# A change to a kernel

A Trainium2 kernel in raw Bass. Each change is traced through the code before it is run; then its result is given, and at the end why.

## The reference

~~~python
import numpy as np
import jax
import jax.numpy as jnp
def _softmax(x, axis=-1):
    return jax.nn.softmax(x, axis=axis)
def _gelu(x):
    return jax.nn.gelu(x, approximate=True)
def _silu(x):
    return jax.nn.silu(x)
def _sigmoid(x):
    return jax.nn.sigmoid(x)
def _layernorm(x, axis=-1, eps=1e-05):
    m = jnp.mean(x, axis=axis, keepdims=True)
    v = jnp.var(x, axis=axis, keepdims=True)
    return (x - m) / jnp.sqrt(v + eps)
def _scatter_add(tgt, idx, src, axis=0):
    return tgt.at[idx].add(src)
def _segment_sum(src, seg, n):
    return jax.ops.segment_sum(src, seg, n)
kernel_name = 'mk_flamingo_gated_d1_seqx_r4_a04bdc'
def setup_inputs(seed: int=0):
    np.random.seed(seed)
    _w = jnp.asarray
    def _rec_inputs():
        import jax
        import jax.numpy as jnp
        _rk = jax.random.key(seed)
        x = -0.0002928 + 1 * jax.random.normal(jax.random.fold_in(_rk, 1), (16, 512, 256), jnp.float32)
        _lenS = 512 - jax.random.randint(jax.random.fold_in(_rk, 7), (16,), 0, max(1, 512 // 4) + 1, jnp.int32)
        _lenS2 = 1601 - jax.random.randint(jax.random.fold_in(_rk, 8), (16,), 0, max(1, 1601 // 4) + 1, jnp.int32)
        _ctx_1024P = jax.random.normal(jax.random.fold_in(_rk, 11), (16, 16, 256), jnp.float32)
        _ctx_1024c = jax.random.dirichlet(jax.random.fold_in(_rk, 511), 0.3 * jnp.ones((16,), jnp.float32), (16, 1601))
        _ctx_1024t = jnp.einsum('bsk,bkd->bsd', _ctx_1024c, _ctx_1024P)
        _ctx_1024t = _ctx_1024t * jax.lax.rsqrt(jnp.mean(jnp.square(_ctx_1024t)) + 1e-12) * 0.953939
        ctx_1024 = -0.000292821 + 1.00034 * (_ctx_1024t + 0.3 * jax.random.normal(jax.random.fold_in(_rk, 611), (16, 1601, 256), jnp.float32))
        _g = jax.random.normal(jax.random.fold_in(_rk, 9001), (2, 1), jnp.float32)
        _g = jnp.sign(_g) * jnp.maximum(jnp.abs(_g), 1.0) + (_g == 0) * 1.0
        g_xattn = _g[0]
        g_ffn = _g[1]
        return (x, ctx_1024, g_xattn, g_ffn)
    x, ctx_1024, g_xattn, g_ffn = _rec_inputs()
    def _L0_xattn_setup():
        import jax, jax.numpy as jnp
        import numpy as np
        HIDDEN = 256
        HEADS = 16
        HEAD_DIM = HIDDEN // HEADS
        SCALE = 1.0 / np.sqrt(HEAD_DIM).astype(np.float32)
        key = jax.random.key(seed)
        ks = jax.random.split(key, 8)
        b, t = (2, 512)
        x = jax.random.normal(ks[0], (b, t, HIDDEN), dtype=jnp.float32)
        context = x
        s = 0.02
        Wq = jax.random.normal(ks[1], (HIDDEN, HIDDEN), dtype=jnp.float32) * s
        Wk = jax.random.normal(ks[2], (HIDDEN, HIDDEN), dtype=jnp.float32) * s
        Wv = jax.random.normal(ks[3], (HIDDEN, HIDDEN), dtype=jnp.float32) * s
        Wo = jax.random.normal(ks[4], (HIDDEN, HIDDEN), dtype=jnp.float32) * s
        bo = jnp.zeros((HIDDEN,), dtype=jnp.float32)
        return {'x': x, 'context': context, 'Wq': Wq, 'Wk': Wk, 'Wv': Wv, 'Wo': Wo, 'bo': bo}
    _L0_xattn_all = _L0_xattn_setup()
    _L0_xattn_in = {k: v for k, v in _L0_xattn_all.items() if k in ('Wq', 'Wk', 'Wv', 'Wo', 'bo')}
    del _L0_xattn_all
    def _L0_ffn_setup():
        import jax, jax.numpy as jnp
        import numpy as np
        CAPACITY = 2
        B, S, D, E, I = (4, 1024, 256, 8, 1024)
        key = jax.random.key(seed)
        k0, k1, k2, k3, k4 = jax.random.split(key, 5)
        x = jax.random.normal(k0, (B, S, D), dtype=jnp.float32)
        gate_w = jax.random.normal(k1, (E, D), dtype=jnp.float32) * 0.006
        w_gate = jax.random.normal(k2, (E, I, D), dtype=jnp.float32) * (1.0 / np.sqrt(D))
        w_up = jax.random.normal(k3, (E, I, D), dtype=jnp.float32) * (1.0 / np.sqrt(D))
        w_down = jax.random.normal(k4, (E, D, I), dtype=jnp.float32) * (1.0 / np.sqrt(I))
        return {'x': x, 'gate_w': gate_w, 'w_gate': w_gate, 'w_up': w_up, 'w_down': w_down}
    _L0_ffn_all = _L0_ffn_setup()
    _L0_ffn_in = {k: v for k, v in _L0_ffn_all.items() if k in ('gate_w', 'w_gate', 'w_up', 'w_down')}
    del _L0_ffn_all
    return {'x': x, 'ctx_1024': ctx_1024, 'g_xattn': g_xattn, 'g_ffn': g_ffn, 'L0_xattn_Wq': _L0_xattn_in['Wq'], 'L0_xattn_Wk': _L0_xattn_in['Wk'], 'L0_xattn_Wv': _L0_xattn_in['Wv'], 'L0_xattn_Wo': _L0_xattn_in['Wo'], 'L0_xattn_bo': _L0_xattn_in['bo'], 'L0_ffn_gate_w': _L0_ffn_in['gate_w'], 'L0_ffn_w_gate': _L0_ffn_in['w_gate'], 'L0_ffn_w_up': _L0_ffn_in['w_up'], 'L0_ffn_w_down': _L0_ffn_in['w_down']}
def reference(x, ctx_1024, g_xattn, g_ffn, L0_xattn_Wq, L0_xattn_Wk, L0_xattn_Wv, L0_xattn_Wo, L0_xattn_bo, L0_ffn_gate_w, L0_ffn_w_gate, L0_ffn_w_up, L0_ffn_w_down):
    import jax
    import jax.numpy as jnp
    def _L0_xattn_ref(x, context, Wq, Wk, Wv, Wo, bo):
        import jax, jax.numpy as jnp
        import numpy as np
        HIDDEN = 256
        HEADS = 16
        HEAD_DIM = HIDDEN // HEADS
        SCALE = 1.0 / np.sqrt(HEAD_DIM).astype(np.float32)
        b, t, c = x.shape
        kv_t = context.shape[1]
        q = x @ Wq.T
        k = context @ Wk.T
        v = context @ Wv.T
        q = q.reshape(b, t, HEADS, HEAD_DIM).transpose(0, 2, 1, 3)
        k = k.reshape(b, kv_t, HEADS, HEAD_DIM).transpose(0, 2, 1, 3)
        v = v.reshape(b, kv_t, HEADS, HEAD_DIM).transpose(0, 2, 1, 3)
        scores = jnp.einsum('bhqd,bhkd->bhqk', q, k) * SCALE
        causal = jnp.tril(jnp.ones((t, kv_t), dtype=bool))
        scores = jnp.where(causal[None, None, :, :], scores, -jnp.inf)
        probs = jax.nn.softmax(scores, axis=-1)
        y = jnp.einsum('bhqk,bhkd->bhqd', probs, v)
        y = y.transpose(0, 2, 1, 3).reshape(b, t, c)
        return y @ Wo.T + bo
    def _L0_ffn_ref(x, gate_w, w_gate, w_up, w_down):
        import jax, jax.numpy as jnp
        import numpy as np
        CAPACITY = 2
        B, S, D = x.shape
        E = gate_w.shape[0]
        k = S // E * CAPACITY
        logits = jnp.einsum('bsd,ed->bse', x, gate_w)
        affinity = jax.nn.softmax(logits, axis=-1)
        affinity = jnp.transpose(affinity, (0, 2, 1))
        gating, idx = jax.lax.top_k(affinity, k)
        bidx = jnp.arange(B)[:, None, None]
        x_in = x[bidx, idx]
        h = jax.nn.silu(jnp.einsum('bekd,eid->beki', x_in, w_gate)) * jnp.einsum('bekd,eid->beki', x_in, w_up)
        x_e = jnp.einsum('beki,edi->bekd', h, w_down)
        out = jnp.zeros_like(x).at[bidx, idx].add(gating[..., None] * x_e)
        return out
    x = x + jnp.tanh(g_xattn[0]) * _L0_xattn_ref(_layernorm(x, axis=-1), ctx_1024, L0_xattn_Wq, L0_xattn_Wk, L0_xattn_Wv, L0_xattn_Wo, L0_xattn_bo)
    x = x + jnp.tanh(g_ffn[0]) * _L0_ffn_ref(_layernorm(x, axis=-1), L0_ffn_gate_w, L0_ffn_w_gate, L0_ffn_w_up, L0_ffn_w_down)
    return x
_drawn_inputs = setup_inputs
def setup_inputs(seed=0):
    import zlib
    import numpy as np
    out = dict(_drawn_inputs(seed))
    spreads = {'L0_xattn_bo': (0.0, 0.1)}
    factors = {'L0_xattn_Wq': 8.0, 'L0_xattn_Wk': 8.0}
    for name, (base, spread) in spreads.items():
        noise = np.random.default_rng([zlib.crc32(name.encode()), seed]).standard_normal(out[name].shape)
        drawn = base * np.exp(spread * noise) if base else spread * noise
        out[name] = jnp.asarray(drawn.astype(out[name].dtype))
    for name, factor in factors.items():
        out[name] = (out[name] * factor).astype(out[name].dtype)
    return out
~~~

## The kernel

This version passes the check below. Parts that the changes do not touch are left out, as marked.

~~~python
from contextlib import ExitStack
import concourse.bass as bass
from concourse import mybir
ALU = mybir.AluOpType
ACT = mybir.ActivationFunctionType
AX = mybir.AxisListType
F32 = mybir.dt.float32
BF16 = mybir.dt.bfloat16
U32 = mybir.dt.uint32
P = 128
BATCH = 16
T = 512
D = 256
HEADS = 16
HD = D // HEADS
NT = T // P
NH2 = D // P
GROUPS = 4
GH = HEADS // GROUPS
EXPERTS = 8
SLOTS = T // EXPERTS * 2
INNER = 1024
EPS = 1e-5
NEG = -1e30
PRODUCTS = [(c, rw, rs) for c in range(NH2) for rw, rs in ((0, 0), (0, 1), (1, 0))]
STACK = 6 * HD
ROWS = STACK + 2
MAX_UNITS = [(0, 0, 4), (1, 0, 2), (1, 2, 2)] + [(i, h, 1) for i in (2, 3) for h in range(GH)]
NMAX = len(MAX_UNITS)
SC_UNITS = []
# ... lines 31 to 36 stand in the diff
POFF = [0, 512, 1024, 896]
PALL = sum(PWIDTH)
def starts_job(p):
    return p[0] in JOBS_A_BATCH and (len(p) < 4 or p[3] == 0)
def steps(body):
    b = body
    order = []
    extra = {
        0: {0: [("pv", b - 1, 1, 0), ("ln1+", b + 1, 0)], 1: [("yt", b - 1, 0), ("pv", b - 1, 1, 1)],
            2: [("yt+", b - 1, 0), ("yb", b - 2, 1)],
            3: [("pv", b - 1, 1, 2), ("mrow", b - 1, 3), ("yb+", b - 2, 1)],
            4: [("mt+", b - 1, 3), ("mt", b - 1, 3)],
            5: [("pv", b - 1, 1, 3), ("o+", b - 2, 0), ("o", b - 2, 0, 0), ("o", b - 2, 0, 1), ("ln1+", b + 1, 1)],
            6: [("pv+", b - 1, 1)],
            7: [("o", b - 2, 1, 0), ("o", b - 2, 1, 1), ("o+", b - 2, 1), ("tx", b + 1, 0), ("tx+", b + 1, 0)],
            9: [("tx", b + 1, 1), ("tx+", b + 1, 1)], 10: [("yt", b - 1, 1), ("stack", b, 2)]},
        1: {1: [("mt", b, 0)], 2: [("yt+", b - 1, 1)],
            3: [("pv", b - 1, 2, 0), ("mt+", b, 0), ("ln2", b - 2, 0)],
# ... lines 55 to 67 left out
        3: {0: [("kstore", b + 1)], 1: [("mt", b, 2)],
            2: [("mrow", b, 2), ("mt+", b, 2), ("yt", b - 1, 3), ("yt+", b - 1, 3)], 3: [("ll+", b - 2)],
            4: [("pv", b, 0, 0), ("ll", b - 2), ("v", b + 1, 0, 0), ("v", b + 1, 0, 1), ("v+", b + 1, 0)],
            5: [("ln1", b + 2, 0)], 6: [("stack", b + 1, 0), ("lt", b - 2), ("lt+", b - 2), ("pv", b, 0, 1)],
            8: [("v+", b + 1, 1), ("v", b + 1, 1, 0), ("pv", b, 0, 2), ("v", b + 1, 1, 1)],
            9: [("stack", b + 1, 1)], 10: [("pv+", b, 0), ("pv", b, 0, 3), ("save", b - 2), ("ln1", b + 2, 1)]},
    }
    for g in range(GROUPS):
        sc = (b, g - 2) if g >= 2 else (b - 1, g + 2)
        for k in range(NMAX):
            order.append(("max", b, g, k))
            if k < NSC:
                order.append(("sc", *sc, k))
# ... lines 81 to 86 left out
def count(b, per, k):
    return b * per + k
def wait(eng, s, value):
    if not isinstance(value, int) or value > 0:
        eng.wait_ge(s, value)
def wait_apart(eng, s, value, passed):
    wait(eng, s, value)
    if not isinstance(value, int):
        eng.sem_inc(passed, 1)
def flamingo(nc, x, ctx_kv, g_xattn, g_ffn, wq, wk, wv, wo, bo, gate_w, w_gate, w_up, w_down, out):
    with ExitStack() as stack:
        def sem(name):
            return stack.enter_context(nc.semaphore(name))
        def sb(ctx, name, shape, dt):
            return ctx.enter_context(nc.sbuf_tensor(name, shape, dt))
        bank = [stack.enter_context(nc.psum_tensor(f"bank{i}", [P, 512], F32)) for i in range(8)]
        max_bank, sc_bank, pv_bank, job_bank = bank[0:2], bank[2:5], bank[5], bank[6:8]
        q_dram = nc.dram_tensor("q_parts", [BATCH, 3, GROUPS, HD * GH, T], BF16, kind="Internal").ap()
        k_dram = nc.dram_tensor("k_parts", [BATCH, 3, GROUPS, HD * GH, T], BF16, kind="Internal").ap()
        tok_dram = nc.dram_tensor("tokens", [BATCH * T, 2 * D], BF16, kind="Internal").ap()
        ident = sb(stack, "ident", [P, P], F32)
        identb = sb(stack, "identb", [P, P], BF16)
        aff = sb(stack, "aff", [P, NT, EXPERTS * BATCH], F32)
        tanh_g = sb(stack, "tanh_g", [P, 2], F32)
        passed = {n: sem(f"passed_{n}") for n in ("dve", "pool", "sp")}
        with ExitStack() as ctx:
            attention(nc, ctx, stack, sb, sem, locals())
        with ExitStack() as ctx:
            experts(nc, ctx, sb, sem, locals())
def attention(nc, ctx, stack, sb, sem, g):
    x, ctx_kv, out = g["x"], g["ctx_kv"], g["out"]
    ident, identb, aff, tanh_g, passed = g["ident"], g["identb"], g["aff"], g["tanh_g"], g["passed"]
# ... lines 119 to 125 stand in the diff
    bias = sb(ctx, "bias", [P, D], F32)
    minus_half = sb(ctx, "minus_half", [P, NT], F32)
    x_t = sb(ctx, "x_t", [P, NT, D], F32)
    ctx_t = sb(ctx, "ctx_t", [P, NT, D], F32)
    res_t = sb(ctx, "res_t", [P, NT, D], F32)
    xn = sb(ctx, "xn", [P, NT, D], F32)
    xT = sb(ctx, "xT", [P, 2, NH2, T], BF16)
    cT = sb(ctx, "cT", [P, 2, NH2, T], BF16)
    parts = {"q": sb(ctx, "q_sb", [P, 3, NH2, T], BF16), "k": sb(ctx, "k_sb", [P, 3, NH2, T], BF16)}
    rest = sb(ctx, "rest", [P, 2, T], F32)
    qs = sb(ctx, "qs", [ROWS, GROUPS, GH, T], BF16)
    ks = sb(ctx, "ks", [ROWS, GROUPS, GH, T], BF16)
    prob = sb(ctx, "prob", [P, 2, GH, PALL], F32)
    v_new = sb(ctx, "v_new", [P, NT, D], F32)
    v_aug = sb(ctx, "v_aug", [P, NT, HEADS, 32], F32)
    mx = sb(ctx, "mx", [P, 2, GH, NT], F32)
    m_parts = sb(ctx, "m_sb", [GH * NT, 2, P], BF16)
    yT = sb(ctx, "yT", [P, T], F32)
    rden = sb(ctx, "rden", [P, NT, GH, 1], F32)
    yq = sb(ctx, "yq", [P, NT, D], F32)
    ynT = sb(ctx, "ynT", [P, 2, NH2, T], BF16)
    x1 = sb(ctx, "x1", [P, NT, D], F32)
    xn2 = sb(ctx, "xn2", [P, NT, D], F32)
    tok = sb(ctx, "tok", [P, NT, 2 * D], BF16)
    xn2T = sb(ctx, "xn2T", [P, NH2, T], F32)
    stats = {n: sb(ctx, f"{n}_stats", [P, NT, 6], F32) for n in ("ln1", "ln2")}
    mean_var = {n: sb(ctx, f"{n}_mv", [P, NT, 2], F32) for n in ("ln1", "ln2")}
    var_eps = {n: sb(ctx, f"{n}_ve", [P, NT], F32) for n in ("ln1", "ln2")}
    rstd = {n: sb(ctx, f"{n}_rstd", [P, NT], F32) for n in ("ln1", "ln2")}
    lmax = sb(ctx, "lmax", [P, NT, 1], F32)
    logit = sb(ctx, "logit", [P, NT, EXPERTS], F32)
    lexp = sb(ctx, "lexp", [P, NT, EXPERTS], F32)
    lsum = sb(ctx, "lsum", [P, NT, 1], F32)
    lrec = sb(ctx, "lrec", [P, NT, 1], F32)
    w_raw = {n: sb(ctx, f"{n}_raw", [P, NH2, D], F32) for n in ("wq", "wk", "wv", "wo")}
    gw_raw = sb(ctx, "gw_raw", [EXPERTS, D], F32)
    gates = sb(ctx, "gates", [P, 2], F32)
    bo_rep = sb(ctx, "bo_rep", [P, D], F32)
    w_loaded = {n: sem(f"{n}_loaded") for n in ("wq", "wk", "wv", "wo", "gate_w")}
# ... lines 165 to 171 stand in the diff
            dst = dst.rearrange("p (g d h) -> p g h d", g=2, h=GH)
            src = src.rearrange("p (g h d) -> p g h d", g=2, h=GH)
        return dst, src
    x_loaded, ctx_loaded, res_loaded = sem("x_loaded"), sem("ctx_loaded"), sem("res_loaded")
    stack_loaded = [sem(f"stack_loaded{i}") for i in range(GROUPS)]
    mrow_loaded = [sem(f"mrow_loaded{i}") for i in range(GROUPS)]
    stored = {n: sem(f"{n}_stored") for n in ("q", "k")}
    x1_stored, tok_stored = sem("x1_stored"), sem("tok_stored")
    filled = {n: sem(f"{n}_filled") for n in JOBS_A_BATCH}
    read = {n: sem(f"{n}_read") for n in JOBS_A_BATCH}
# ... lines 182 to 188 stand in the diff
    ln_aggr = {n: sem(f"{n}_aggr_done") for n in ("ln1", "ln2")}
    ln_var = {n: sem(f"{n}_var_done") for n in ("ln1", "ln2")}
    ln_rstd = {n: sem(f"{n}_rstd_done") for n in ("ln1", "ln2")}
    ln_done = {n: sem(f"{n}_done") for n in ("ln1", "ln2")}
    tok_hi, tok_lo = sem("tok_hi"), sem("tok_lo")
    lmax_done, lexp_done, lsum_done, lrec_done, aff_done = (
        sem(n) for n in ("lmax_done", "lexp_done", "lsum_done", "lrec_done", "aff_done"))
    def rounds(eng, body):
        for b in (-1, 0, 1, 2):
            for p in steps(b):
                body(b, p)
        with eng.Fori(3, BATCH - 2) as b:
            for p in steps(b):
                body(b, p)
        for b in range(BATCH - 2, BATCH + 2):
            for p in steps(b):
                body(b, p)
    def free_bank(pe, b, p):
        mine = JOB_BANK[key(p)]
        jobs = [q for q in steps(b) if starts_job(q) and JOB_BANK[key(q)] == mine]
        at = [key(q) for q in jobs].index(key(p))
        if at:
            q = jobs[at - 1]
# ... lines 212 to 217 left out
    with nc.Block() as block:
        @block.sync
        def _(sp):
            def hold(s, value):
                wait_apart(sp, s, value, passed["sp"])
            def load(b):
                hold(ln_done["ln1"], count(b, NT, 0))
                sp.dma_start(x_t[:, :, :], x[b].rearrange("(i p) d -> p i d", p=P)).then_inc(x_loaded, 16)
                hold(filled["tc"], count(b, NH2, 0))
                sp.dma_start(ctx_t[:, :, :], ctx_kv[b][0:T, :].rearrange("(i p) d -> p i d", p=P)).then_inc(ctx_loaded, 16)
            def piece(body, p):
# ... lines 229 to 234 left out
                elif kind in ("qstore", "kstore"):
# ... lines 236 to 238 left out
                    for t in range(NH2):
                        dst = dram[:, 2 * t:2 * t + 2, :, :].rearrange("r g c t -> (g c) r t")
                        sp.dma_start(dst, parts[n][:, :, t, :]).then_inc(stored[n], 16)
                elif kind == "stack":
# ... lines 243 to 245 left out
                    hold(sc_filled, count(b, GROUPS * NSC, (gr + 1 - GROUPS) * NSC))
                    at = 0
                    for r in (3, 2, 1):
                        for i in range(r):
                            rows = slice(at + i * HD, at + (i + 1) * HD)
                            src = q_dram[b][i, gr].rearrange("(d h) t -> d (h t)", h=GH)
                            sp.dma_start(qs[rows, gr, :, :].rearrange("p h t -> p (h t)"), src)\
                                .then_inc(stack_loaded[gr], 16)
                            src = k_dram[b][3 - r, gr].rearrange("(d h) t -> d (h t)", h=GH)
                            sp.dma_start(ks[rows, gr, :, :].rearrange("p h t -> p (h t)"), src)\
                                .then_inc(stack_loaded[gr], 16)
                        at += r * HD
                elif kind == "mrow":
                    gr = p[2]
                    n = count(b, GROUPS, gr)
                    hold(read["mt"], n + 1)
                    hold(sc_filled, count(b, GROUPS * NSC, (gr + 1 - GROUPS) * NSC))
                    for r in range(2):
                        dst = qs[STACK + r:STACK + r + 1, gr, :, :].rearrange("p h (i q) -> p (h i) q", i=NT)
                        sp.dma_start(dst, m_parts[:, r, :]).then_inc(mrow_loaded[gr], 16)
                elif kind == "save":
# ... lines 267 to 269 left out
                    if isinstance(b, int):
                        dst = tok_dram[b * T:(b + 1) * T, :]
                    else:
                        dst = tok_dram[bass.ts(b, T), :]
                    sp.dma_start(dst.rearrange("(i p) d -> p i d", p=P), tok[:, :, :]).then_inc(tok_stored, 16)
# ... lines 275 to 281 left out
            sp.dma_start(bo_rep[:, :], g["bo"].partition_broadcast(P)).then_inc(gates_loaded, 16)
            sp.dma_start(gates[:, 0:1], g["g_xattn"].partition_broadcast(P)).then_inc(gates_loaded, 16)
            sp.dma_start(gates[:, 1:2], g["g_ffn"].partition_broadcast(P)).then_inc(gates_loaded, 16)
# ... lines 285 to 287 left out
        @block.tensor
        def _(pe):
            pe.wait_ge(consts, CONSTS)
            for n, (name, o) in enumerate(order):
                pe.wait_ge(w_loaded[name], 16)
                if n >= 2:
                    pe.wait_ge(evac, n - 1)
                for i in range(NH2):
                    last = nc.tensor.transpose(job_bank[n % 2][:, i * P:(i + 1) * P],
                                               w_raw[name][:, o, i * P:(i + 1) * P], ident[:, :])
                last.then_inc(turned, 1)
            n = len(order)
            pe.wait_ge(w_loaded["gate_w"], 16)
            pe.wait_ge(evac, n - 1)
            for i in range(NH2):
                last = nc.tensor.transpose(job_bank[n % 2][:, i * EXPERTS:(i + 1) * EXPERTS],
                                           gw_raw[:, i * P:(i + 1) * P], ident[0:EXPERTS, 0:EXPERTS])
            last.then_inc(turned, 1)
            pe.wait_ge(evac, n + 1)
            pe.wait_ge(cast, 2)
            def piece(body, p):
# ... lines 309 to 313 left out
                if kind == "max":
                    gr, k = p[2], p[3]
                    i, h0, nh = MAX_UNITS[k]
                    n = count(b, GROUPS * NMAX, gr * NMAX + k)
                    if k == 0:
                        wait(pe, stack_loaded[gr], count(b, 192, 192))
                    wait(pe, max_read, n - 1)
                    w = P * (i + 1)
                    dst = max_bank[(gr * NMAX + k) % 2]
                    for h in range(nh):
                        nc.tensor.matmul(dst[:, h * w:(h + 1) * w], qs[0:STACK, gr, h0 + h, i * P:(i + 1) * P],
                                         ks[0:STACK, gr, h0 + h, 0:w], start=True, stop=False)
                        last = nc.tensor.matmul(dst[:, h * w + w - P:(h + 1) * w], identb[:, :], mask_qk[:, :],
                                                start=False, stop=True)
                    last.then_inc(max_filled, 1)
                elif kind == "sc":
                    gr, k = p[2], p[3]
                    h0, nh, tiles = SC_UNITS[k]
                    if k == 0:
                        wait(pe, mrow_loaded[gr], count(b, 32, 32))
                    wait(pe, exp_done, count(b, GROUPS * NSC, gr * NSC + SC_BEFORE[k] + 1))
                    at = 0
# ... lines 336 to 352 stand in the diff
                        last = nc.tensor.matmul(pv_bank[32 * h:32 * h + 32, j * P:T], v_aug[:, j, gr * GH + h, :],
                                                prob[:, gr % 2, h, POFF[j]:POFF[j] + PWIDTH[j]],
                                                start=(j == 0), stop=(j == NT - 1))
                    if j == NT - 1:
                        last.then_inc(pv_filled, 1)
                elif kind == "mt":
                    gr = p[2]
                    wait(pe, max_read, count(b, GROUPS * NMAX, (gr + 1) * NMAX))
                    nc.tensor.transpose(to[0:GH * NT, 0:P], mx[:, gr % 2, :, :].rearrange("p h i -> p (h i)"),
                                        ident[:, :]).then_inc(filled[kind], 1)
                elif kind == "yt":
                    wait(pe, pv_read, count(b, GROUPS, p[2] + 1))
                    for i in range(NT):
                        last = nc.tensor.transpose(to[:, i * P:(i + 1) * P], yT[:, i * P:(i + 1) * P], ident[:, :])
                    last.then_inc(filled[kind], 1)
                elif kind in ("yb", "tx", "tc", "xt"):
                    half = p[2]
                    src = {"yb": yq, "tx": xn, "tc": ctx_t, "xt": xn2}[kind]
                    if kind == "yb":
                        wait(pe, read["yt"], count(b, GROUPS, 2 * half + 2))
                    elif kind == "tx":
                        wait(pe, ln_done["ln1"], count(b, NT, NT))
# ... lines 375 to 378 left out
                    for i in range(NT):
                        last = nc.tensor.transpose(to[:, i * P:(i + 1) * P], src[:, i, half * P:(half + 1) * P],
                                                   ident[:, :])
                    last.then_inc(filled[kind], 1)
                elif kind in ("q", "k"):
# ... lines 384 to 387 left out
                    for n in range(3 * p[3], 3 * p[3] + 3):
                        c, rw, rs = PRODUCTS[n]
                        last = nc.tensor.matmul(to[:, :], wT["w" + kind][:, rw, c, t * P:(t + 1) * P],
                                                src[:, rs, c, :], start=(n == 0), stop=(n == len(PRODUCTS) - 1))
                    if p[3] == 1:
                        last.then_inc(filled[kind], 1)
                elif kind in ("v", "o"):
# ... lines 395 to 398 left out
                    for n, (c, rw, rs) in enumerate(PRODUCTS):
                        last = nc.tensor.matmul(to[:, i2 * D:(i2 + 1) * D], src[:, rs, c, i * P:(i + 1) * P],
                                                wT["w" + kind][:, rw, c, :], start=(n == 0),
                                                stop=(n == len(PRODUCTS) - 1))
                    if p[3] == 1:
                        last.then_inc(filled[kind], 1)
                elif kind == "ll":
                    wait(pe, read["xt"], count(b, 2, 2))
                    for c in range(NH2):
                        for i in range(NT):
                            last = nc.tensor.matmul(to[32 * i:32 * i + 32, 0:P], gwT[:, c, :],
                                                    xn2T[:, c, i * P:(i + 1) * P],
                                                    start=(c == 0), stop=(c == NH2 - 1))
                    last.then_inc(filled[kind], 1)
# ... lines 413 to 416 left out
        @block.scalar
        def _(act):
            act.wait_ge(gates_loaded, 48)
            nc.scalar.activation(tanh_g[:, :], gates[:, :], ACT.Tanh).then_inc(tanh_done, 1)
            for n, (name, o) in enumerate(order):
                act.wait_ge(turned, n + 1)
                for i in range(NH2):
                    dst, src = turned_weights(name, o, i, 0, job_bank[n % 2])
                    last = nc.scalar.activation(dst, src, ACT.Copy)
                last.then_inc(hi_taken, 1)
            n = len(order)
            act.wait_ge(turned, n + 1)
            act.wait_ge(evac, n)
            nc.scalar.activation(gwT[:, :, 0:EXPERTS], job_bank[n % 2][:, 0:NH2 * EXPERTS].rearrange(
                "p (i c) -> p i c", i=NH2), ACT.Copy).then_inc(evac, 1)
            def piece(body, p):
# ... lines 433 to 436 left out
                if kind == "sc":
                    gr, k = p[2], p[3]
                    h0, nh, tiles = SC_UNITS[k]
                    n = count(b, GROUPS, gr)
                    if k == 0:
                        wait(act, pv_filled, n - 1)
                    wait(act, sc_filled, n * NSC + k + 1)
                    w = sum(PWIDTH[j] for j in tiles)
                    nc.scalar.activation(prob[:, gr % 2, h0:h0 + nh, POFF[tiles[0]]:POFF[tiles[0]] + w],
                                         sc_bank[SC_BANK[k]][:, 0:nh * w].rearrange("p (h w) -> p h w", h=nh),
                                         ACT.Exp, scale=float(HD) ** -0.5).then_inc(exp_done, 1)
                elif kind == "pv+":
                    n = count(b, GROUPS, p[2])
# ... lines 450 to 452 left out
                elif kind == "mt+":
                    n = count(b, GROUPS, p[2])
                    wait(act, filled["mt"], n + 1)
                    wait(act, mrow_loaded[p[2] - 1], count(b, 32, 32 if p[2] else 0))
                    nc.scalar.activation(m_parts[:, 0, :], src[0:GH * NT, 0:P], ACT.Copy, scale=-1.0)\
                        .then_inc(hi_done["mt"], 1)
                elif kind in ("tx+", "tc+", "yb+", "xt+"):
                    half = p[2]
                    dst, user, per = {"tx": (xT, "q", 2), "tc": (cT, "v", 2), "yb": (ynT, "o", 2),
# ... lines 462 to 464 left out
                    if job == "xt":
                        nc.scalar.activation(dst[:, half, :], src[:, :], ACT.Copy).then_inc(read[job], 1)
                    else:
                        nc.scalar.activation(dst[:, 0, half, :], src[:, :], ACT.Copy).then_inc(hi_done[job], 1)
# ... lines 469 to 487 left out
        @block.vector
        def _(dve):
            def norm_stats(n, src, b, half):
# ... lines 491 to 494 left out
                wait_apart(dve, ln_stats[n], count(b, NT, NT), passed["dve"])
# ... lines 496 to 498 left out
                wait(dve, ln_rstd[n], count(b, 1, 0))
                nc.vector.tensor_scalar_add(var_eps[n][:, :], mean_var[n][:, :, 1], EPS).then_inc(ln_var[n], 1)
            def norm_apply(n, dst, src, b, half):
                wait(dve, ln_rstd[n], count(b, 1, 1))
                for i in (2 * half, 2 * half + 1):
                    nc.vector.tensor_scalar(dst[:, i, :], src[:, i, :], mean_var[n][:, i, 0:1],
                                            rstd[n][:, i:i + 1], ALU.subtract, ALU.mult).then_inc(ln_done[n], 1)
            def piece(body, p):
# ... lines 507 to 510 left out
                if kind == "max":
                    gr, k = p[2], p[3]
                    i, h0, nh = MAX_UNITS[k]
                    w = P * (i + 1)
                    if k == 0:
                        wait(dve, filled["mt"], count(b, GROUPS, gr - 1))
                    wait(dve, max_filled, count(b, GROUPS * NMAX, gr * NMAX + k + 1))
                    nc.vector.tensor_reduce(mx[:, gr % 2, h0:h0 + nh, i], max_bank[(gr * NMAX + k) % 2][
                        :, 0:nh * w].rearrange("p (h w) -> p h w", h=nh), AX.X, ALU.max).then_inc(max_read, 1)
                elif kind == "mt+":
                    wait(dve, hi_done["mt"], count(b, GROUPS, p[2] + 1))
                    nc.vector.scalar_tensor_tensor(m_parts[:, 1, :], src[0:GH * NT, 0:P], -1.0, m_parts[:, 0, :],
                                                   ALU.mult, ALU.subtract).then_inc(read["mt"], 1)
                elif kind in ("tx+", "tc+", "yb+"):
                    half = p[2]
                    dst = {"tx": xT, "tc": cT, "yb": ynT}[job]
                    wait(dve, hi_done[job], count(b, 2, half + 1))
                    nc.vector.tensor_tensor(dst[:, 1, half, :], src[:, :], dst[:, 0, half, :], ALU.subtract)\
# ... lines 529 to 536 left out
                elif kind == "yt+":
                    gr = p[2]
                    n = count(b, GROUPS, gr + 1)
                    wait(dve, filled["yt"], n)
                    view = src[:, :].rearrange("p (i h c) -> p i h c", i=NT, h=GH)
# ... lines 542 to 544 left out
                    nc.vector.tensor_tensor(
                        yq[:, :, gr * GH * HD:(gr + 1) * GH * HD].rearrange("p i (h d) -> p i h d", h=GH),
                        view[:, :, :, 0:HD], rden[:, :, :, :].broadcast_to([P, NT, GH, HD]), ALU.mult)\
# ... lines 548 to 558 left out
                elif kind == "ln1":
                    wait(dve, x_loaded, count(b, 16, 16))
                    norm_stats("ln1", x_t, b, p[2])
                elif kind == "ln1+":
                    wait(dve, filled["tx"], count(b, 2, 0))
                    norm_apply("ln1", xn, x_t, b, p[2])
# ... lines 565 to 571 left out
                elif kind == "vaug":
                    wait(dve, pv_filled, count(b, GROUPS, 0))
                    wait(dve, read["v"], count(b, 2, 2))
                    nc.vector.tensor_copy(v_aug[:, :, :, 0:HD],
                                          v_new[:, :, :].rearrange("p i (h d) -> p i h d", h=HEADS))\
                        .then_inc(vaug_done, 1)
                elif kind == "lt+":
                    wait(dve, filled["lt"], count(b, 1, 1))
                    view = src[:, 0:P].rearrange("p (i e) -> p i e", i=NT)[:, :, 0:EXPERTS]
                    nc.vector.tensor_reduce(lmax[:, :, 0], view, AX.X, ALU.max).then_inc(lmax_done, 1)
                    wait(dve, lmax_done, count(b, 1, 1))
                    wait(dve, lexp_done, count(b, 1, 0))
                    nc.vector.tensor_tensor(logit[:, :, :], view, lmax[:, :, :].broadcast_to([P, NT, EXPERTS]),
                                            ALU.subtract).then_inc(read["lt"], 1)
                    wait(dve, lexp_done, count(b, 1, 1))
                    nc.vector.tensor_reduce(lsum[:, :, 0], lexp[:, :, :], AX.X, ALU.add).then_inc(lsum_done, 1)
                    wait(dve, lsum_done, count(b, 1, 1))
                    nc.vector.reciprocal(lrec[:, :, :], lsum[:, :, :]).then_inc(lrec_done, 1)
                    wait(dve, lrec_done, count(b, 1, 1))
                    dst = aff[:, :, :].rearrange("p i (e b) -> p i e b", b=BATCH)
                    dst = dst[:, :, :, b:b + 1] if isinstance(b, int) else dst[:, :, :, bass.ds(b, 1)]
                    nc.vector.tensor_tensor(dst.rearrange("p i e o -> p i (e o)"), lexp[:, :, :],
                                            lrec[:, :, :].broadcast_to([P, NT, EXPERTS]),
                                            ALU.mult).then_inc(aff_done, 1)
            nc.vector.memset(ks[STACK:ROWS, :, :, :], 1.0).then_inc(cast, 1)
            dve.wait_ge(consts, CONSTS)
            nc.vector.tensor_copy(identb[:, :], ident[:, :]).then_inc(cast, 1)
            piece(-1, ("ln1", 0, 0))
            piece(-1, ("ln1", 0, 1))
            for n, (name, o) in enumerate(order):
                dve.wait_ge(hi_taken, n + 1)
                for i in range(NH2):
                    dst, src = turned_weights(name, o, i, 1, job_bank[n % 2])
                    hi, _ = turned_weights(name, o, i, 0, job_bank[n % 2])
                    last = nc.vector.tensor_tensor(dst, src, hi, ALU.subtract)
                last.then_inc(evac, 1)
            dve.wait_ge(gates_loaded, 48)
            dve.wait_ge(tanh_done, 1)
            nc.vector.tensor_scalar(bias[:, :], bo_rep[:, :], tanh_g[:, 0:1], None, ALU.mult).then_inc(bias_done, 1)
            rounds(dve, piece)
        @block.gpsimd
        def _(pool):
            def piece(body, p):
                kind, b = p[0], p[1]
                if kind in ("ln1", "ln2") and p[2] == 1:
                    wait(pool, ln_var[kind], count(b, 1, 1))
                    wait(pool, ln_done[kind], count(b, NT, 0))
                    nc.gpsimd.tensor_tensor(out=rstd[kind][:, :], in0=var_eps[kind][:, :], in1=minus_half[:, :],
                                            op=ALU.pow).then_inc(ln_rstd[kind], 1)
                elif kind in ("q+", "k+"):
                    job, t = kind[0], p[2]
                    wait_apart(pool, read[job], count(b, 2, t + 1), passed["pool"])
                    nc.gpsimd.tensor_copy(parts[job][:, 1, t, :], rest[:, t, :]).then_inc(part_mid, 1)
                    wait(pool, part_mid, count(b, 4, t + (2 if job == "k" else 0) + 1))
                    nc.gpsimd.tensor_tensor(out=parts[job][:, 2, t, :], in0=rest[:, t, :],
                                            in1=parts[job][:, 1, t, :], op=ALU.subtract).then_inc(rest_split, 1)
                elif kind == "res":
                    wait(pool, res_loaded, count(b, 16, 16))
# ... lines 630 to 635 stand in the diff
                    nc.gpsimd.tensor_copy(tok[:, :, 0:D], xn2[:, :, :]).then_inc(tok_hi, 1)
                    wait(pool, tok_hi, count(b, 1, 1))
                    nc.gpsimd.tensor_tensor(out=tok[:, :, D:2 * D], in0=xn2[:, :, :], in1=tok[:, :, 0:D],
                                            op=ALU.subtract).then_inc(tok_lo, 1)
# ... lines 640 to 656 stand in the diff
            rounds(pool, piece)
def experts(nc, ctx, sb, sem, g):
    ident, identb, aff, tanh_g, passed = g["ident"], g["identb"], g["aff"], g["tanh_g"], g["passed"]
    bank, tok_dram = g["bank"], g["tok_dram"]
    out_rows = g["out"].rearrange("b t d -> (b t) d")
    gate_bank, up_bank, y_bank, tok_bank, w_bank = bank[0:2], bank[2:4], bank[4:6], bank[6], bank[7]
    CHUNK = BATCH // 4
    CHUNKS = BATCH // CHUNK
    IT = INNER // P
    WJOBS = 12
    ROUNDS = SLOTS // 8
    work = sb(ctx, "work", [P, T], F32)
    top = sb(ctx, "top", [P, SLOTS], F32)
    top_at = sb(ctx, "top_at", [P, SLOTS], U32)
    top_atf = sb(ctx, "top_atf", [P, SLOTS], F32)
    batch_base = sb(ctx, "batch_base", [P, EXPERTS * BATCH], F32)
    row_of = sb(ctx, "row_of", [P, EXPERTS * BATCH], U32)
    gating = sb(ctx, "gating", [P, EXPERTS * BATCH], F32)
    row_now = sb(ctx, "row_now", [P, 2, BATCH], U32)
# ... lines 676 to 678 left out
    w_in = {n: sb(ctx, f"{n}T", [P, 2, 2, NH2, INNER], BF16) for n in ("gate", "up")}
    w_out = sb(ctx, "downT", [P, 2, 2, IT, D], BF16)
    rows = sb(ctx, "rows", [P, 2, CHUNK, 2 * D], BF16)
    tokT = sb(ctx, "tokT", [P, 2, 2, NH2, T], BF16)
    silu = sb(ctx, "silu", [P, 2, T], F32)
    h32 = sb(ctx, "h32", [P, 2, T], F32)
    h = sb(ctx, "h", [P, 2, 2, IT, T], BF16)
# ... lines 686 to 690 left out
    S = {n: sem(n) for n in names}
    raw_loaded = {n: sem(f"{n}_raw_loaded") for n in w_raw}
    gathered = [[sem(f"gathered{i}{j}") for j in range(CHUNK)] for i in range(2)]
    scattered = [[sem(f"scattered{i}{j}") for j in range(CHUNK)] for i in range(2)]
    PARTS = ("gate", "up", "down")
    def schedule(pair):
        order = []
        for par in range(2):
            e = pair * 2 + par
            for c in range(CHUNKS):
                nxt = (e, par, c + 1) if c + 1 < CHUNKS else (e + 1, 1 - par, 0)
                aft = (e, par, c + 2) if c + 2 < CHUNKS else (e + 1, 1 - par, c + 2 - CHUNKS)
                last = (e, par, c - 1) if c else (e - 1, 1 - par, CHUNKS - 1)
# ... lines 704 to 714 left out
                order += [("down", *last, s) for s in range(CHUNK)]
# ... lines 716 to 742 left out
    with nc.Block() as block:
        @block.sync
        def _(sp):
            src = {"gate": g["w_gate"], "up": g["w_up"], "down": g["w_down"]}
            def piece(p):
                if p[0] == "load":
                    _, e, _, _, n = p
                    wait(sp, S["w_turned"], (e - 1) * WJOBS + 4 * (PARTS.index(n) + 1))
# ... lines 751 to 753 left out
        @block.gpsimd
        def _(pool):
            nc.gpsimd.iota(batch_base[:, :], pattern=[[0, EXPERTS], [T, BATCH]], base=0, channel_multiplier=0,
                           allow_small_or_imprecise_dtypes=True).then_inc(S["base_made"], 1)
            def piece(p):
# ... lines 759 to 766 left out
                elif kind == "gather":
                    s = p[4]
                    if s == 0:
                        wait(pool, S["row_now_made"], e + 1)
                        wait_apart(pool, S["tok_turned"], (n - 1) * CHUNK, passed["pool"])
# ... lines 772 to 775 left out
                elif kind == "down":
                    s = p[4]
                    wait_apart(pool, S["y_read"], n * CHUNK + s + 1, passed["pool"])
# ... lines 779 to 786 left out
        @block.tensor
        def _(pe):
            for i in range(NT):
                last = nc.tensor.transpose(gate_bank[0][:, i * P:(i + 1) * P], aff[:, i, :], ident[:, :])
            last.then_inc(S["rows_turned"], 1)
            def piece(p):
                kind, e, par, c = p[:4]
                n = e * CHUNKS + c
                if kind == "weights":
# ... lines 796 to 802 left out
                    for j in range(4):
# ... lines 804 to 809 left out
                        last = nc.tensor.transpose(weights_bank(e, k)[:, j * P:(j + 1) * P], src, ident[:, :])
                    last.then_inc(S["w_turned"], 1)
# ... lines 812 to 816 left out
                elif kind == "tok":
# ... lines 818 to 821 left out
                    for j in range(4):
                        last = nc.tensor.transpose(to[:, j * P:(j + 1) * P], rows[:, c % 2, s, j * P:(j + 1) * P],
                                                   identb[:, :])
                    last.then_inc(S["tok_turned"], 1)
                elif kind == "up":
# ... lines 827 to 831 left out
                    for name, banks, freed, filled in (("gate", gate_bank, "silu_done", "gate_filled"),
                                                       ("up", up_bank, "h_done", "up_filled")):
                        wait(pe, S[freed], m - 1)
                        for dh in range(NH2):
# ... lines 836 to 839 left out
                            last = nc.tensor.matmul(banks[it % 2][:, :], lo, xh, start=False, stop=(dh == NH2 - 1))
                        last.then_inc(S[filled], 1)
                elif kind == "down":
# ... lines 843 to 848 left out
                    for it in range(IT):
# ... lines 850 to 853 left out
                        last = nc.tensor.matmul(to, hl, wh, start=False, stop=(it == IT - 1))
                    last.then_inc(S["down_done"], 1)
            run(pe, piece, BEFORE, AFTER)
        @block.scalar
# ... lines 858 to 894 left out
        @block.vector
        def _(dve):
# ... lines 897 to 899 left out
            for r in range(ROUNDS):
                at = slice(8 * r, 8 * r + 8)
                nc.vector.max(top[:, at], work[:, :]).then_inc(S["top_found"], 1)
                dve.wait_ge(S["top_found"], r + 1)
                nc.vector.max_index(top_at[:, at], top[:, at], work[:, :]).then_inc(S["top_located"], 1)
                dve.wait_ge(S["top_located"], r + 1)
                if r < ROUNDS - 1:
                    nc.vector.match_replace(work[:, :], top[:, at], work[:, :], -1.0).then_inc(S["top_taken"], 1)
                    dve.wait_ge(S["top_taken"], r + 1)
            nc.vector.tensor_copy(top_atf[:, :], top_at[:, :]).then_inc(S["at_float"], 1)
            def piece(p):
# ... lines 911 to 932 left out
                elif kind == "tok":
# ... lines 934 to 937 left out
                    dst = tokT[:, c % 2, :, :, s * P:(s + 1) * P].rearrange("p r d t -> p (r d) t")
                    nc.vector.tensor_copy(dst, tok_bank[:, :].bitcast(BF16)[:, 0:4 * P].rearrange(
# ... lines 940 to 954 left out
def kernel(**inputs):
# ... lines 956 to 964 left out
    args.append(nc.dram_tensor("out_0", (BATCH, T, D), F32, kind="ExternalOutput").ap())
# ... lines 966 to 968 left out
~~~

## The check

Each version is built for the chip and then run in the instruction-level simulator with its race detector on. The run must end, and the outputs must be finite and agree with the reference within bounds. A version can fail by a data race, a semaphore race, a deadlock, NaN or inf, wrong values, a read of memory that it has not written, or a refusal by the build. The simulator fills memory that was never written with NaN and refuses most reads of bytes that still belong to an earlier tile.

## Change 1, to the kernel above

~~~diff
--- before.py
+++ after.py
@@ -31,6 +31,8 @@
 for _h in (0, 2):
     SC_UNITS += [(_h, 1, (0,)), (_h, 1, (1, 3)), (_h + 1, 1, (0,)), (_h + 1, 1, (1, 3)), (_h, 2, (2,))]
 NSC = len(SC_UNITS)
+MASK_ORDER = [0, 1, 3, 2]
+MASKED_AFTER = {7: (0,), 8: (1, 3), 9: (2,)}
 SC_BANK = [0, 1, 2, 0, 1, 2, 0, 1, 2, 1]
 SC_BEFORE = [6 - NSC, 9 - NSC, 8 - NSC, 0, 1, 2, 3, 4, 5, 7]
 PWIDTH = [T - P * j for j in range(NT)]
@@ -119,7 +121,6 @@
     max_bank, sc_bank, pv_bank, job_bank = g["max_bank"], g["sc_bank"], g["pv_bank"], g["job_bank"]
     q_dram, k_dram, tok_dram = g["q_dram"], g["k_dram"], g["tok_dram"]
     mask_qk = sb(ctx, "mask_qk", [P, P], BF16)
-    mask_kq = sb(ctx, "mask_kq", [P, P], BF16)
     wT = {n: sb(ctx, f"{n}T", [P, 2, NH2, D], BF16) for n in ("wq", "wk", "wv", "wo")}
     gwT = sb(ctx, "gwT", [P, NH2, 32], F32)
     llT = sb(ctx, "llT", [P, P], F32)
@@ -165,7 +166,7 @@
     gates_loaded, consts, cast, turned, hi_taken, evac, tanh_done, bias_done = (
         sem(n) for n in ("gates_loaded", "consts", "cast", "turned", "hi_taken", "evac", "tanh_done", "bias_done"))
     order = [(n, o) for n in ("wq", "wk", "wv", "wo") for o in range(NH2)]
-    CONSTS = 9
+    CONSTS = 7
     def turned_weights(name, o, i, r, src_bank):
         dst, src = wT[name][:, r, i, o * P:(o + 1) * P], src_bank[:, i * P:(i + 1) * P]
         if name in ("wq", "wk"):
@@ -182,7 +183,7 @@
     hi_done = {n: sem(f"{n}_hi_done") for n in ("q", "k", "mt", "tx", "tc", "yb")}
     rest_split = sem("rest_split")
     max_filled, max_read = sem("max_filled"), sem("max_read")
-    sc_filled, exp_done = sem("sc_filled"), sem("exp_done")
+    sc_filled, exp_done, masked = sem("sc_filled"), sem("exp_done"), sem("masked")
     pv_filled, pv_read = sem("pv_filled"), sem("pv_read")
     rden_done, vaug_done, res_done = sem("rden_done"), sem("vaug_done"), sem("res_done")
     ln_stats = {n: sem(f"{n}_stats_done") for n in ("ln1", "ln2")}
@@ -336,17 +337,15 @@
                     for h in range(nh):
                         for j in tiles:
                             dst = sc_bank[SC_BANK[k]]
-                            nc.tensor.matmul(dst[:, at:at + PWIDTH[j]], ks[:, gr, h0 + h, j * P:(j + 1) * P],
-                                             qs[:, gr, h0 + h, j * P:T], start=True, stop=False)
-                            last = nc.tensor.matmul(dst[:, at:at + P], identb[:, :], mask_kq[:, :],
-                                                    start=False, stop=True)
+                            last = nc.tensor.matmul(dst[:, at:at + PWIDTH[j]], ks[:, gr, h0 + h, j * P:(j + 1) * P],
+                                                    qs[:, gr, h0 + h, j * P:T], start=True, stop=True)
                             at += PWIDTH[j]
                     last.then_inc(sc_filled, 1)
                 elif kind == "pv":
                     gr, j = p[2], p[3]
                     n = count(b, GROUPS, gr)
+                    wait(pe, masked, n * NT + MASK_ORDER.index(j) + 1)
                     if j == 0:
-                        wait(pe, exp_done, (n + 1) * NSC)
                         wait(pe, vaug_done, count(b, 1, 1))
                         wait(pe, pv_read, n)
                     for h in range(GH):
@@ -630,6 +629,13 @@
                     nc.gpsimd.tensor_tensor(out=res_t[:, :, :], in0=res_t[:, :, :],
                                             in1=bias[:, :].unsqueeze(1).broadcast_to([P, NT, D]),
                                             op=ALU.add).then_inc(res_done, 1)
+                elif kind == "sc" and p[3] in MASKED_AFTER:
+                    gr, k = p[2], p[3]
+                    wait_apart(pool, exp_done, count(b, GROUPS, gr) * NSC + k + 1, passed["pool"])
+                    for j in MASKED_AFTER[k]:
+                        block = prob[:, gr % 2, :, POFF[j]:POFF[j] + P]
+                        nc.gpsimd.affine_select(out=block, in_=block, compare_op=ALU.is_ge, fill=0.0, base=0,
+                                                pattern=[[0, GH], [1, P]], channel_multiplier=-1).then_inc(masked, 1)
                 elif kind == "xs":
                     wait(pool, ln_done["ln2"], count(b, NT, NT))
                     wait_apart(pool, tok_stored, count(b, 16, 0), passed["pool"])
@@ -640,17 +646,14 @@
             part_mid = sem("part_mid")
             nc.gpsimd.memset(ident[:, :], 0.0).then_inc(consts, 1)
             nc.gpsimd.memset(mask_qk[:, :], 0.0).then_inc(consts, 1)
-            nc.gpsimd.memset(mask_kq[:, :], 0.0).then_inc(consts, 1)
             nc.gpsimd.memset(gwT[:, :, EXPERTS:32], 0.0).then_inc(consts, 1)
             nc.gpsimd.memset(minus_half[:, :], -0.5).then_inc(consts, 1)
             nc.gpsimd.memset(v_aug[:, :, :, :], 1.0).then_inc(consts, 1)
-            pool.wait_ge(consts, 6)
+            pool.wait_ge(consts, 5)
             nc.gpsimd.affine_select(out=ident[:, :], in_=ident[:, :], compare_op=ALU.not_equal, fill=1.0,
                                     base=0, pattern=[[-1, P]], channel_multiplier=1).then_inc(consts, 1)
             nc.gpsimd.affine_select(out=mask_qk[:, :], in_=mask_qk[:, :], compare_op=ALU.is_ge, fill=NEG,
                                     base=0, pattern=[[-1, P]], channel_multiplier=1).then_inc(consts, 1)
-            nc.gpsimd.affine_select(out=mask_kq[:, :], in_=mask_kq[:, :], compare_op=ALU.is_ge, fill=NEG,
-                                    base=0, pattern=[[1, P]], channel_multiplier=-1).then_inc(consts, 1)
             pool.wait_ge(consts, CONSTS)
             piece(-1, ("ln1", 0, 1))
             pool.wait_ge(bias_done, 1)
~~~

### Trace

1. Hunks in order.
- Constants: `MASK_ORDER = [0, 1, 3, 2]` and `MASKED_AFTER = {7: (0,), 8: (1, 3), 9: (2,)}` are added.
- `mask_kq` is removed from SBUF.
- `CONSTS` goes from 9 to 7.
- The semaphore `masked` is added.
- PE "sc": the matmul `identb @ mask_kq` into `sc_bank` goes, leaving one matmul with start and stop. PE "pv": the wait on `exp_done` at `(n + 1) * NSC` is replaced by a wait on `masked` for every j.
- Pool "sc": waits on `exp_done`, runs `affine_select` in place on `prob[:, gr % 2, :, POFF[j]:POFF[j] + P]` with fill 0.0, increments `masked`.
- Pool prologue: one memset and one select go; `wait_ge(consts, 6)` becomes 5.

2. `consts`. Five memsets remain (`ident`, `mask_qk`, `gwT`, `minus_half`, `v_aug`), giving 5, which matches the first wait. Two selects bring it to 7, equal to `CONSTS`. The counts agree.

3. Which unit writes which block. `SC_UNITS` has NSC = 10: k0 head 0 tile 0; k1 head 0 tiles 1, 3; k2 head 1 tile 0; k3 head 1 tiles 1, 3; k4 heads 0-1 tile 2; k5 to k9 the same for heads 2-3. Tile 0 is last written at k7, tiles 1 and 3 at k8, tile 2 at k9. That is `MASKED_AFTER`. The Pool wait is `n * 10 + k + 1`: for n = 0 it is 8, 9, 10; for n = 5 it is 58, 59, 60; for n = 63 it is 638, 639, 640. Only the Exp activation increments `exp_done`, once per unit, on a strict FIFO queue, so the value k + 1 covers units 0 to k. All four heads of each block are written before the select reads them.

4. Geometry of the select. PWIDTH = 512, 384, 256, 128; POFF = 0, 512, 1024, 896; PALL = 1280. The blocks are columns 0:128, 512:640, 896:1024, 1024:1152, each the first 128 columns of its tile, where queries `j * P:T` start, so the diagonal block. Partitions are keys. The expression is `column - partition >= 0` with step 0 over the GH heads, the same coefficients as the removed `mask_kq` select (`[1, P]`, `channel_multiplier=-1`). Entries with key after query become 0.0. The operand is fp32 SBUF, legal for GpSimd. The four blocks are disjoint, so consecutive selects share no bytes, and the Exp of k8 and k9 writes columns the k7 select does not touch.

5. `masked` counts. Increments per group come in the order tile 0, 1, 3, 2. PE waits for `4n + 1` at j = 0, `4n + 2` at j = 1, `4n + 4` at j = 2, `4n + 3` at j = 3: 1, 2, 4, 3 for n = 0 and 253, 254, 256, 255 for n = 63. Can `4n + 2` be met by tile 3's increment ahead of tile 1's? The Trainium skill, "TensorE: Matmul & The Clock Gate", gives GpSimd as strict FIFO per Q7 core, and an instruction completes when all eight cores finish, so the tile 1 select completes first. Pool is the only incrementer. The lines that skip out-of-range batches on Pool are not printed.

6. The removed wait `exp_done >= (n + 1) * NSC`. Each "pv" j reads only its own tile, `POFF[j]:POFF[j] + PWIDTH[j]`, and reaches the Exp writes through `masked` and Pool's wait. For the overwrite of `prob[:, gr % 2]` two groups later, ACT holds `wait(act, pv_filled, n - 1)`; `pv_filled` follows j = 3, and PE has passed the wait `4n + 4` at j = 2, so all four selects are finished. The reuse of `sc_bank` stays under `SC_BEFORE`, unchanged.

7. Deadlock. Pool now stalls at "sc" k7 to k9 in schedule order. It waits on ACT's Exp at the same position; "pv" of group (b, 0) sits in g = 3, after its "sc" in g = 2, and (b - 1, 1) in g = 0 follows its "sc" in g = 3 of the earlier body. Each new wait points to an equal or earlier position and Pool waits on nothing from "pv". No cycle appears in the printed lines; the "pv" positions of group 3 are left out.

8. Values entering the Exp. The score matmul uses all ROWS = 98 rows; rows 96-97 carry `ks` = 1.0 times `m_parts`, the negated maximum. That maximum comes from "max", which still adds `mask_qk`, so it is the maximum over keys at or before the query. Earlier the future keys in the diagonal block got NEG before the Exp and gave 0. Now they reach `ACT.Exp` as `(s - m) * 0.25`, which is positive whenever a future key outscores the allowed ones. Can it pass 88.7, the fp32 overflow point?

9. Size of the scores. Wq and Wk have spread 0.02 × 8 = 0.16. Layernormed x has unit spread, so each q entry has spread 0.16 × 16 = 2.56; the context has unit rms, so k entries are also near 2.56. A scaled score has spread 2.56 × 2.56 × 4 × 0.25 = 6.6. The worst case is query 0, with one allowed key and 127 future keys: the gap is q·(k_f − k_0)/4, spread up to about 9.3. Only the first few queries are exposed, since m soon turns positive: about 256 batch-head pairs × a few queries × 127 keys. By norms, |q| is about 10 and reaches about 16 in such a sample; |k_f − k_0| is about 14.5 and reaches about 25 with concentrated mixtures. Even perfectly aligned these give 16 × 25 / 4 = 100, and in 16 dimensions the cosine seldom passes 0.75. A gap of 40 to 60 is the expected extreme. For later queries overflow needs a future score near 90 or more, over 13 spreads. The Exp stays finite, near e^60 at most.

10. After the select. The large values are replaced by 0.0, not multiplied, before any "pv" matmul reads them, so numerator and denominator (the ones in `v_aug`) sum over allowed keys only. Even an inf would be overwritten before PE reads it. The kept entries equal those of the earlier version. With `start=True, stop=True` each matmul overwrites its own columns, and the Trainium skill, "PSUM — Partial Sum Buffer", states that `first_mm` clears bits, not data, so the neighbouring tile in the bank survives.

11. Weighing. Counts on `consts`, `exp_done` and `masked` agree on first, middle and last groups, and the mask keeps the same entries. The riskiest new access is the in-place select on `prob`, closed on entry by `wait_apart(pool, exp_done, ... + k + 1, ...)` and on exit by `wait(pe, masked, n * NT + MASK_ORDER.index(j) + 1)`. The remaining risks are an overflowing Exp, which the estimate of step 9 puts out of reach, and the unprinted schedule lines. The version should pass.

Verdict before the run: it passes the check (chance of passing: 77 in 100).

### Result

The version produced NaN or inf.

~~~text
NonfiniteError: dt.float32@bank2_set:[[512, 128], [1, 512]]_acted has 2 nonfinite elements, 0.0030517578125%
~~~

## Trying a fix

The message names the Exp output over `bank2`, which is `sc_bank[0]`: 2 of 128 × 512 values, 0.00305%, are nonfinite. Only units k = 0, 3 and 6 fill that bank across 512 columns. With the score mask gone, future keys of a diagonal block reach `ACT.Exp` as 0.25 × (s − m), while "max" still takes m after `mask_qk` has pushed them to −1e30. A raw gap above about 355 passes 88.7 and gives inf before the select can write 0.0; step 9's estimate was too low. A repair must bound the gap without underflowing allowed keys. A finite fill of −256 in `mask_qk` makes m at least future − 256, so the exponent stays near 64 or below. Softmax cancels the shift; no extra instruction or semaphore is needed.

~~~diff
--- before.py
+++ after.py
@@ -653,5 +653,5 @@
             nc.gpsimd.affine_select(out=ident[:, :], in_=ident[:, :], compare_op=ALU.not_equal, fill=1.0,
                                     base=0, pattern=[[-1, P]], channel_multiplier=1).then_inc(consts, 1)
-            nc.gpsimd.affine_select(out=mask_qk[:, :], in_=mask_qk[:, :], compare_op=ALU.is_ge, fill=NEG,
+            nc.gpsimd.affine_select(out=mask_qk[:, :], in_=mask_qk[:, :], compare_op=ALU.is_ge, fill=-256.0,
                                     base=0, pattern=[[-1, P]], channel_multiplier=1).then_inc(consts, 1)
             pool.wait_ge(consts, CONSTS)
~~~

Each query's maximum now covers every future key of its diagonal block, lowered by 256, which bf16 holds exactly. Future exponents end near 64. When a scaled gap G exceeds 64, the best allowed key has exponent 64 − G, about −36 at G = 100, so denominator and reciprocal stay normal up to a gap near 150. No count or space changes. What remains is a synchronisation fault in the new Pool masking that the early stop hid; the printed waits make that unlikely. Chance of passing: 88 in 100.

The patched version passed the check.

The patched version passes, which confirms the bounded exponent on the drawn inputs; it was not run on a chip. The fault is cured by one constant, and the masking stays on Pool. Given up is an allowed key at exponent 0: past a gap of about 151 the allowed sum leaves the normal fp32 range. "Names the Exp output" is an inference: the message gives an activation result over `bank2`, not its function. The patch bears it out, since its one line acts on the Exp only through the maximum that is subtracted.

## Why change 1 failed

The rule comes from the message: a nonfinite activation result stops the run, whatever overwrites it later. Before the change, the `identb @ mask_kq` matmul put NEG on future keys ahead of the Exp, so they gave 0. By the code, the select with `fill=0.0` replaces those entries before "pv" reads them, so likely only the checker objects.

The trace in hindsight. Step 8 asked the right question; step 9 closed it on a guess: "A gap of 40 to 60 is the expected extreme." Its own aligned figure, 16 × 25 / 4 = 100, already exceeded 88.7, so no bound existed, and "reaches about 25" was never derived. The reference draws the context from a `dirichlet` with 0.3 over 16 components, normalised by one global mean. The mean sum of squared weights is 1.3 / 5.8 = 0.22, so a token on a single component has about twice the average norm: |k| near 21 against 10, and two such keys on different components lie about 30 apart before any spread. The tail is heavier than step 9 allowed, and "The Exp stays finite" is false.

Step 10's "Even an inf would be overwritten before PE reads it" holds for the output, but it does not settle the check, which lists NaN or inf as a failure of its own. Step 11 then repeated the guess: "which the estimate of step 9 puts out of reach" is false. With no line bounding the argument, step 11 should have ranked NaN or inf first. The patched version supplies such a line in the finite fill of `mask_qk`.

To carry over. When a mask moves from before an Exp to after it while the subtracted maximum still covers only allowed keys, look for a line that bounds the argument of the masked entries. Where only a spread estimate stands below 88.7, treat the overflow as open, since an inf in the activation result fails the check even if it is overwritten.
